# A change to a kernel

A Trainium2 kernel in raw Bass. Each change is traced through the code before it is run; then its result is given, and at the end why.

## The inputs

From the reference program:

~~~python
kernel_name = 'mk_xattn_seq_d4_seqx_r8_8b941d'
~~~

The reference program's inputs, by name, type and shape:

~~~text
x: float32 [8, 256, 256]
ctx_1024: float32 [8, 1601, 128]
pos_1xS: int32 [1, 256]
mask_BxS_ik0: int32 [8, 256]
mask_BxS2_bk0: bool [8, 1601]
L0_xattn_ln_in_w: float32 [256]
L0_xattn_ln_post_attn_w: float32 [256]
L0_xattn_ln_post_cross_w: float32 [256]
L0_xattn_v_qkv: float32 [256, 768]
L0_xattn_l_qkv: float32 [256, 768]
L0_xattn_v_dense: float32 [256, 256]
L0_xattn_l_dense: float32 [256, 256]
L0_xattn_cq_w: float32 [256, 128]
L0_xattn_ckv_w: float32 [128, 256]
L0_xattn_cdense_w: float32 [128, 256]
L0_xattn_v_gate: float32 [256, 688]
L0_xattn_v_up: float32 [256, 688]
L0_xattn_v_down: float32 [688, 256]
L0_xattn_l_gate: float32 [256, 688]
L0_xattn_l_up: float32 [256, 688]
L0_xattn_l_down: float32 [688, 256]
L1_xattn_ln_q_g: float32 [256]
L1_xattn_ln_q_b: float32 [256]
L1_xattn_Wq: float32 [256, 1024]
L1_xattn_Wkv: float32 [128, 2048]
L1_xattn_Wo: float32 [1024, 256]
L1_xattn_attn_gate: float32 [1]
L1_xattn_ln_ff_g: float32 [256]
L1_xattn_ln_ff_b: float32 [256]
L1_xattn_W1: float32 [256, 1024]
L1_xattn_W2: float32 [1024, 256]
L1_xattn_ff_gate: float32 [1]
L2_xattn_W_mem: float32 [256, 128]
L2_xattn_W_gate: float32 [256, 512]
L2_xattn_b_gate: float32 [256]
L2_xattn_norm_w: float32 [256]
L3_xattn_W_mem: float32 [256, 128]
L3_xattn_W_gate: float32 [256, 512]
L3_xattn_b_gate: float32 [256]
L3_xattn_norm_w: float32 [256]
~~~

## The kernel

This version passes the check below. Parts that the changes do not touch are left out, as marked.

~~~python
import numpy as np
import concourse.bass as bass
from concourse import mybir
from contextlib import ExitStack
F32, F32R, BF16 = mybir.dt.float32, mybir.dt.float32r, mybir.dt.bfloat16
I32, U8 = mybir.dt.int32, mybir.dt.uint8
ACT, ALU, AX = mybir.ActivationFunctionType, mybir.AluOpType, mybir.AxisListType
P = 128
B, S, D = 8, 256, 256
DC = D // P
C = 128
NK = 1601
KT = -(-NK // P)
KLAST = NK - (KT - 1) * P
NKP = NK + NK % 2
MW = -(-NKP // 4)
NC = 4
KCH = [(i * (NKP // 8 * 2), NKP // 8 * 2 if i < NC - 1 else NKP - i * (NKP // 8 * 2)) for i in range(NC)]
# ... lines 19 to 21 left out
NG = NH // 4
NP = NH // 2
# ... lines 24 to 42 left out
    def banks(self, name, n, width=512):
# ... lines 44 to 167 left out
    def values(self, sp, b):
        sp.dma_start(self.v[:, b % 2], self.v_d[b]).then_inc(self.v_loaded[b % 2], 16)
# ... lines 170 to 189 left out
        var_ready, ln_ready, rs_ready = ph.sem("var_ready"), ph.sem("ln_ready"), ph.sem("rs_ready")
# ... lines 191 to 193 left out
        v_ready, v_copied, v_set, out_free = (ph.sem(n) for n in ("v_ready", "v_copied", "v_set", "out_free"))
# ... lines 195 to 320 left out
PRIME = 4
# ... lines 322 to 324 left out
def counted(eng, sem, n):
    if isinstance(n, int) and n <= 0:
        return
    eng.wait_ge(sem, n + PRIME)
# ... lines 329 to 349 left out
def following(u, per):
    b, p, g, n = u
    if g + 1 < per:
        return b, p, g + 1, n + 1
    return None if isinstance(b, int) and b == B - 1 else (b + 1, 1 - p, 0, n + 1)
def self_attention(nc, c, ph, early, ahead_, out_d):
    with ph:
# ... lines 357 to 365 left out
        max_ready, maxed, negmax_ready, diag_ready = (ph.sem(n) for n in ("max_ready", "maxed", "negmax_ready", "diag_ready"))
        s0_ready, s1_ready, p0_ready, p1_ready = (ph.sem(n) for n in ("s0_ready", "s1_ready", "p0_ready", "p1_ready"))
        av_ready, av_copied, sum_ready, ln_ready, rsum_ready, out_ready = (
            ph.sem(n) for n in ("av_ready", "av_copied", "sum_ready", "ln_ready", "rsum_ready", "out_ready"))
        ROWS = (slice(0, 64), slice(64, P))
        def two_banks(ps, width):
            return ps[:].rearrange("p (i x) -> p i x", i=2)[:, :, 0:width]
        with nc.Block() as block:
# ... lines 374 to 408 left out
                def step(u, nxt):
                    b, p, g, n = u
                    pool.wait_ge(rsum_ready, n + 1 + PRIME)
                    pool.wait_ge(stored[g], b * 64 + PRIME)
                    nc.gpsimd.tensor_tensor(out[:, g], av[:, g % 2], rsum[:], ALU.mult).then_inc(out_ready, 1)
# ... lines 414 to 441 left out
            def _(dve):
# ... lines 443 to 461 left out
                def step(u, nxt):
                    if nxt and following(nxt, NG):
                        maxima(following(nxt, NG))
                each_unit(NG, ahead, step)
            @block.tensor
            def _(pe):
# ... lines 468 to 484 left out
                def scores(u, t):
                    b, p, g, n = u
                    lo, w = t * P, S - t * P
# ... lines 488 to 503 left out
                def values(u, t):
# ... lines 505 to 529 left out
                def step(u, nxt):
# ... lines 531 to 628 left out
def first_layer_output(nc, c, ph, early, ahead, x1_d, q_d):
    with ph:
# ... lines 631 to 637 left out
        ae0_ready, ae_ready, at_ready, x1_ready, sq_ready, var_ready, ln_ready, rs_ready, xn_ready = (
# ... lines 639 to 779 left out
def width(t):
    return P if t < KT - 1 else KLAST
class Cross0Early:
# ... lines 783 to 803 left out
    def context_chunk(self, nc, pool, c, b, p, i):
        keys, w = slice(KCH[i][0], KCH[i][0] + KCH[i][1]), KCH[i][1]
# ... lines 806 to 824 left out
def cross_attention_0(nc, src, c, ph, early, ahead_, out_d):
    with ph:
# ... lines 827 to 829 left out
        k_high = ph.sb("k_high", [P, 2, 2, 512], F32R)
        ks = ph.sb("ks", [P, NG, NKP], F32R)
        partmax, negmax = ph.sb("partmax", [P, 2, 2, 2, NC]), ph.sb("negmax", [P, 2, 4])
# ... lines 833 to 836 left out
        m_ps, s_ps, av_ps = ph.banks("m", 2, 1024), ph.banks("s", 3), ph.banks("av", 1)[0]
        stored, ln_ready = ph.sems2("stored"), ph.sem("ln_ready")
        kp_ready, k_high_ready, k_ready, vp_ready, cv_ready = (
            ph.sem(n) for n in ("kp_ready", "k_high_ready", "k_ready", "vp_ready", "cv_ready"))
        max_ready, maxed, negmax_ready, diag_ready, shift_ready, shifted = (
            ph.sem(n) for n in ("max_ready", "maxed", "negmax_ready", "diag_ready", "shift_ready", "shifted"))
        s_ready, probs_ready, probs_used, av_copied, sum_ready, rsum_ready, out_ready = (
            ph.sem(n) for n in ("s_ready", "probs_ready", "probs_used", "av_copied", "sum_ready", "rsum_ready", "out_ready"))
        NM = 4 * NC
        ROWS = (slice(0, 64), slice(64, P))
# ... lines 847 to 851 left out
        K_SET, K_SET_AHEAD, V_SET, SHIFT_SET, SUM_SET = (1, 1), (0, 1), (0, 1), 1, 1
        k_at, v_at, shift_at = {2: (0, 0), 3: (0, 1), 5: (1, 0), 6: (1, 1)}, 4, 11
        def tile(u, nxt, step):
            if step >= KT:
                u, step = nxt, step - KT
# ... lines 857 to 862 left out
        with nc.Block() as block:
            @block.sync
            def _(sp):
# ... lines 866 to 874 left out
                def step(u, nxt):
# ... lines 876 to 895 left out
            def _(pool):
                prime(pool, diag_ready, out_ready)
                def diagonals(u):
# ... lines 899 to 914 left out
                def step(u, nxt):
                    b, p, g, n = u
                    if nxt:
                        diagonals(nxt)
                    pool.wait_ge(rsum_ready, n + 1 + PRIME)
                    pool.wait_ge(stored[g % 2], (b * 2 + g // 2) * 64 + PRIME)
                    nc.gpsimd.tensor_tensor(out[:, g % 2], av[:], rsum[:], ALU.mult).then_inc(out_ready, 1)
                    if g == 0 and not (isinstance(b, int) and b == B - 1):
                        context_parts(b + 1, 1 - p)
                units(pool, NG, diagonals, step)
            @block.scalar
            def _(act):
# ... lines 927 to 936 left out
                def values(u, i):
# ... lines 938 to 964 left out
                def inverse_sum(u):
                    b, p, g, n = u
                    act.wait_ge(ln_ready, n + 1 + PRIME)
                    act.wait_ge(out_ready, n + PRIME)
                    nc.scalar.activation(rsum[:], ln_sum[:], ACT.Exp, scale=-1.0).then_inc(rsum_ready, 1)
# ... lines 970 to 1007 left out
                def step(u, nxt):
                    for t in range(2, KT + 1):
                        beside(u, nxt, t)
                    if nxt:
                        beside(nxt, following(nxt, NG), 1, u)
                    else:
                        log_sum(u)
                        inverse_sum(u)
                units(act, NG, ahead, step)
            @block.vector
            def _(dve):
                prime(dve, k_ready, maxed, negmax_ready, shifted, av_copied)
                def k_half(u, i, h, sets=K_SET):
                    b, p, g, n = u
                    k0, w = KCH[2 * i + h]
# ... lines 1023 to 1025 left out
                def maxima(u, q, sets=M_SET):
                    b, p, g, n = u
                    (jt, i), w = divmod(q, NC), KCH[q % NC][1]
                    if q == 0:
                        dve.wait_ge(negmax_ready, n * 2 - 1 + PRIME)
                    dve.wait_ge(max_ready, n * NM + q + 1 + PRIME)
                    if q == 8:
                        dve.wait_ge(negmax_ready, n * 2 + PRIME)
                    nc.vector.tensor_reduce(partmax[:, :, jt // 2, jt % 2, i:i + 1], m_pair(sets[q], w), AX.X, ALU.max
                                            ).then_inc(maxed, 1)
                def negative_maxima(u, j):
                    b, p, g, n = u
                    dve.wait_ge(maxed, n * NM + 8 * j + 8 + PRIME)
# ... lines 1039 to 1041 left out
                def add_shift(u):
                    b, p, g, n = u
                    dve.wait_ge(shift_ready, n + 1 + PRIME)
                    nc.vector.tensor_tensor(qd[:, g].rearrange("p j s -> p (j s)"), m_ps[SHIFT_SET][:, 0:2 * S],
                                            qd[:, g].rearrange("p j s -> p (j s)"), ALU.add).then_inc(shifted, 1)
                def copy_av(u):
                    b, p, g, n = u
                    dve.wait_ge(probs_used, (n + 1) * KT + PRIME)
                    dve.wait_ge(out_ready, n + PRIME)
                    nc.vector.tensor_copy(av[:], av_ps[:, 0:S]).then_inc(av_copied, 1)
# ... lines 1052 to 1071 left out
                def ahead(u):
                    second = following(u, NG)
# ... lines 1074 to 1088 left out
                def step(u, nxt):
                    for t in range(1, KT + 1):
                        beside(u, nxt, t)
                units(dve, NG, ahead, step)
            @block.tensor
            def _(pe):
                prime(pe, kp_ready, vp_ready, max_ready, shift_ready, s_ready, probs_used, sum_ready)
                pe.wait_ge(w_ready, 32)
                def k_chunk(u, i, h, sets=K_SET):
                    b, p, g, n = u
                    k0, w = KCH[2 * i + h]
                    if i == 0 and h == 0:
                        pe.wait_ge(wl_ready, 1)
                        pe.wait_ge(cl_ready, (b + 1) * NC + PRIME)
                    o, cols, keys = m_ps[sets[i]][:, h * 512:h * 512 + w], slice(g * P, (g + 1) * P), slice(k0, k0 + w)
                    nc.tensor.matmul(o, wk_hi[:, cols], c_hi[:, p, keys], start=True, stop=False)
                    nc.tensor.matmul(o, wk_hi[:, cols], c_lo[:, p, keys], start=False, stop=False)
                    nc.tensor.matmul(o, wk_lo[:, cols], c_hi[:, p, keys], start=False, stop=True).then_inc(kp_ready, 1)
# ... lines 1107 to 1113 left out
                def maxima(u, q, sets=M_SET):
# ... lines 1115 to 1117 left out
                    if q == 0:
                        pe.wait_ge(k_ready, (n + 1) * 4 + PRIME)
# ... lines 1120 to 1131 left out
                def scores(of_tile):
                    (b, p, g, n), t = of_tile
                    w = width(t)
                    if t == 0:
                        pe.wait_ge(shifted, n + 1 + PRIME)
                    for r in range(2):
                        k = g * KT * 2 + 2 * t + r
                        pe.wait_ge(probs_ready, b * NG * KT * 2 + (k - 2 if k > 2 else (-1, 0, 0)[k]) + PRIME)
                        nc.tensor.matmul(s_ps[bank(of_tile, r)][0:w], ks[ROWS[r], g, t * P:t * P + w], qd[ROWS[r], g],
                                         start=True, stop=True).then_inc(s_ready, 1)
                def values(of_tile):
                    (b, p, g, n), t = of_tile
                    w = width(t)
                    pe.wait_ge(probs_ready, (n * KT + t + 1) * 2 + PRIME)
# ... lines 1146 to 1152 left out
                def max_item(nxt, after, q):
                    n = nxt[3]
                    if q == 11 and nxt[2] == 0:
                        pe.wait_ge(cv_ready, nxt[0] * 2 + 1 + PRIME)
                    elif q == 15 and after:
                        pe.wait_ge(k_ready, after[3] * 4 + 4 + PRIME)
                    elif q == 15:
                        pe.wait_ge(ln_ready, n - 1 + PRIME)
                    else:
                        pe.wait_ge(maxed, n * NM + FREED[q] + PRIME)
                    maxima(nxt, q)
                def max_after_item(nxt, after, q):
                    if q < 2:
                        pe.wait_ge(maxed, nxt[3] * NM + 15 + q + PRIME)
                    elif q == 4:
                        pe.wait_ge(shifted, nxt[3] + 1 + PRIME)
                    else:
                        pe.wait_ge(maxed, after[3] * NM + FREED[q] + PRIME)
                    maxima(after, q)
                def key_item(nxt, after, i, h):
                    if i == 0 and h == 0:
                        pe.wait_ge(ln_ready, nxt[3] - 1 + PRIME)
                    elif i == 1 and nxt[2] == 0 and h == 0:
                        pe.wait_ge(cv_ready, nxt[0] * 2 + 2 + PRIME)
                    elif i == 1 and nxt[2]:
                        pe.wait_ge(k_ready, after[3] * 4 + h + 1 + PRIME)
                    k_chunk(after, i, h)
# ... lines 1180 to 1187 left out
                def ahead(u):
                    second = following(u, NG)
# ... lines 1190 to 1194 left out
                    for q in range(NM):
                        if q > 1:
                            pe.wait_ge(maxed, q - 1 + PRIME)
                        maxima(u, q, M_SET_AHEAD)
                    for i in range(2):
                        pe.wait_ge(maxed, NM - 1 + i + PRIME)
# ... lines 1201 to 1207 left out
                    for q in range(1, 7):
                        if q == 1:
                            pe.wait_ge(shifted, 1 + PRIME)
                        else:
                            pe.wait_ge(maxed, NM + q - 1 + PRIME)
# ... lines 1213 to 1215 left out
                def step(u, nxt):
                    b, p, g, n = u
                    after = nxt and following(nxt, NG)
                    for t in range(1, KT + 1):
                        now = tile(u, nxt, t)
                        soon = tile(u, nxt, t + 1)
                        items = max_at.get(t, ()) if nxt else ()
                        later = max_after_at.get(t, ()) if after else ()
                        first = 1 if t < 11 else 0
                        if soon:
                            scores(soon)
                        for q in items[:1]:
                            max_item(nxt, after, q)
                        if nxt and t == shift_at:
                            pe.wait_ge(maxed, (after[3] * NM + 2 if after else nxt[3] * NM + 16) + PRIME)
                            shift(nxt)
                        if after and t in k_at:
                            key_item(nxt, after, *k_at[t])
                        for q in later[:first]:
                            max_after_item(nxt, after, q)
                        if now:
                            values(now)
                        for q in items[1:]:
                            max_item(nxt, after, q)
                        if nxt and nxt[2] == 0 and t == v_at:
                            pe.wait_ge(maxed, nxt[3] * NM + 11 + PRIME)
                            values_made(nxt, 0)
                            pe.wait_ge(k_ready, after[3] * 4 + 2 + PRIME)
# ... lines 1244 to 1247 left out
                    if after:
                        pe.wait_ge(maxed, after[3] * NM + 5 + PRIME)
                    elif nxt:
                        pe.wait_ge(shifted, nxt[3] + 1 + PRIME)
                    else:
                        pe.wait_ge(ln_ready, n + PRIME)
# ... lines 1254 to 1257 left out
                units(pe, NG, ahead, step)
def v_share(g):
    lo = (0, 4, 7, 10, 13)
    return range(lo[g % 4], lo[g % 4 + 1])
# ... lines 1262 to 1270 left out
def cross_attention_1(nc, c, ph, early, ahead_, masked_d, out_d):
    with ph:
# ... lines 1273 to 1275 left out
        k_hi, k_lo = ph.sb("k_hi", [P, 2, NKP], F32R), ph.sb("k_lo", [P, 2, NKP], F32R)
        q_hi, q_lo, shf = (ph.sb(n, [P, 2, S], F32R) for n in ("q_hi", "q_lo", "shf"))
        v = ph.sb("v", [P, 2, KT, 512])
        partmax, negmax = ph.sb("partmax", [P, 4, NC]), ph.sb("negmax", [P, 4])
# ... lines 1280 to 1285 left out
        s_ps, r_ps, av_ps = ph.banks("s", 2, 1024), ph.banks("r", 3), ph.banks("av", 1)[0]
        loaded, stored, chunk_loaded = ph.sems2("loaded"), ph.sems2("stored"), [ph.sem(f"chunk_loaded{i}") for i in range(NC - 1)]
        ln_ready, bias_ready = ph.sem("ln_ready"), ph.sem("bias_ready")
        w_hi_ready, w_lo_ready = ph.sem("w_hi_ready"), ph.sem("w_lo_ready")
        kp_ready, kh_ready, k_ready, vp_ready, v_ready, qh_ready, q_ready = (
            ph.sem(n) for n in ("kp_ready", "kh_ready", "k_ready", "vp_ready", "v_ready", "qh_ready", "q_ready"))
        max_ready, maxed, negmax_ready, diag_ready, shift_ready, shifted = (
            ph.sem(n) for n in ("max_ready", "maxed", "negmax_ready", "diag_ready", "shift_ready", "shifted"))
        s_ready, probs_ready, probs_used, added, av_copied, sum_ready, rsum_ready, out_ready = (
            ph.sem(n) for n in ("s_ready", "probs_ready", "probs_used", "added", "av_copied", "sum_ready", "rsum_ready", "out_ready"))
# ... lines 1296 to 1307 stand in the diff
            b, p, g, n = u
# ... lines 1309 to 1317 stand in the diff
                return None
            return (half_batch[0] * 2 + half_batch[2]) * KT + share[j] + 1
        with nc.Block() as block:
            @block.sync
            def _(sp):
                prime(sp, *stored)
                def load(b, p):
                    counted(sp, probs_used, (b - 1) * NP * KT + EARLY - PRIME)
# ... lines 1326 to 1331 left out
                def ahead(u):
                    for i, (k0, width_) in enumerate(KCH):
                        keys = slice(k0, k0 + width_)
                        for part, dst in enumerate((c_hi, c_lo)):
                            sp.dma_start(dst[:, 0, keys].bitcast(F32), masked_d[0, :, part, keys]
                                         ).then_inc(chunk_loaded[i] if i < NC - 1 else loaded[0], 16)
                def step(u, nxt):
                    b, p, g, n = u
                    after = nxt and following(nxt, NP)
# ... lines 1341 to 1351 left out
                units(sp, NP, ahead, step)
# ... lines 1353 to 1355 left out
            def _(pool):
                prime(pool, added, added, q_ready, out_ready)
                def queries_low(u):
                    b, p, g, n = u
                    pool.wait_ge(qh_ready, n + 1 + PRIME)
                    nc.gpsimd.tensor_tensor(q_lo[:, g % 2], qp[:, g % 2], q_hi[:, g % 2], ALU.subtract).then_inc(q_ready, 1)
                def add(u, t):
                    b, p, g, n = u
                    w = width(t)
                    pool.wait_ge(probs_ready, n * KT + t + 1 + PRIME)
# ... lines 1366 to 1369 left out
                    slot = g * KT + t
                    left = probs[:, (slot - 1) % NPB] if t == 1 else acc[0:w, g % 2]
                    nc.gpsimd.tensor_tensor(acc[0:w, g % 2], left, probs[0:w, slot % NPB], ALU.add).then_inc(added, 1)
# ... lines 1373 to 1378 left out
                def step(u, nxt):
                    for t in range(4, KT):
                        add(u, t)
                    if nxt:
                        if following(nxt, NP):
                            queries_low(following(nxt, NP))
                        for t in range(1, 4):
                            add(nxt, t)
                    result(u)
                def ahead(u):
                    queries_low(u)
                    queries_low(following(u, NP))
                    for t in range(1, 4):
                        add(u, t)
                units(pool, NP, ahead, step)
            @block.scalar
            def _(act):
                act.preload_act_table_set(EXP_LN)
                prime(act, kh_ready, v_ready, probs_ready, av_copied, ln_ready, rsum_ready)
                act.wait_ge(w_ready, 16)
# ... lines 1399 to 1410 stand in the diff
                    n = (b * 2 + h) * KT + t
                    act.wait_ge(vp_ready, n + 1 + PRIME)
# ... lines 1413 to 1427 stand in the diff
                    b, p, g, n = u
                    act.wait_ge(probs_used, (n + 1) * KT + EARLY)
                    act.wait_ge(out_ready, n + PRIME)
                    nc.scalar.activation(av[:], av_ps[:, 0:S], ACT.Copy).then_inc(av_copied, 1)
                def inverse_sum(u):
                    b, p, g, n = u
                    act.wait_ge(sum_ready, n + 1 + PRIME)
                    nc.scalar.activation(ln_sum[:], r_ps[SUM_BANK][:, 0:S], ACT.Ln).then_inc(ln_ready, 1)
                    act.wait_ge(ln_ready, n + 1 + PRIME)
                    act.wait_ge(out_ready, n + PRIME)
                    nc.scalar.activation(rsum[:], ln_sum[:], ACT.Exp, scale=-1.0).then_inc(rsum_ready, 1)
# ... lines 1439 to 1480 stand in the diff
                prime(dve, k_ready, qh_ready, maxed, negmax_ready, diag_ready, shifted)
                for part in range(2):
                    cols = slice(part * NP * P, (part + 1) * NP * P)
                    dve.wait_ge(w_hi_ready, part + 1)
                    nc.vector.tensor_tensor(w_lo[:, cols], w[:, cols], w_hi[:, cols], ALU.subtract).then_inc(w_lo_ready, 1)
                def queries(u):
                    b, p, g, n = u
                    if g == 0:
                        counted(dve, probs_ready, (b - 1) * NP * KT)
                        nc.vector.tensor_scalar(bias[:, p], c["key_bias"][:, b, :], 1.0, None, ALU.mult).then_inc(bias_ready, 1)
                    dve.wait_ge(q_loaded[g % 2], (b * (NP // 2) + g // 2 + 1) * 16)
# ... lines 1492 to 1511 stand in the diff
                    dve.wait_ge(maxed, (n + 1) * NM + PRIME)
                    dve.wait_ge(diag_ready, n + PRIME)
                    nc.vector.tensor_reduce(negmax[:], partmax[:], AX.X, ALU.max, negate=True).then_inc(negmax_ready, 1)
                    dve.wait_ge(negmax_ready, n + 1 + PRIME)
                    dve.wait_ge(shift_ready, n + PRIME)
                    nc.vector.tensor_tensor(diag[:].rearrange("p j (t s) -> p (j t) s", t=2),
                                            c["ident"][:].unsqueeze(1).to_broadcast([P, 4, P]),
                                            negmax[:].unsqueeze(2).to_broadcast([P, 4, P]), ALU.mult).then_inc(diag_ready, 1)
                def copy_shift(u):
                    b, p, g, n = u
                    dve.wait_ge(shift_ready, n + 1 + PRIME)
                    nc.vector.tensor_copy(shf[:, g % 2], r_ps[SHIFT_BANK][:, 0:S]).then_inc(shifted, 1)
                def ahead(u):
# ... lines 1525 to 1563 stand in the diff
                        pe.wait_ge(chunk_loaded[i], 32)
                    elif i == 0 or isinstance(n, int) and n == 0:
# ... lines 1566 to 1572 stand in the diff
                def v_tile(hb, t, ps):
                    b, p, h = hb
                    w = width(t)
                    pe.wait_ge(loaded[p], half(b, p) * 32 + 32)
                    pe.wait_ge(w_lo_ready, 2)
                    o, cols, keys = ps[0:w], slice(NP * P + h * 512, NP * P + h * 512 + 512), slice(t * P, t * P + w)
# ... lines 1579 to 1585 stand in the diff
                    if q % 4 == 0:
# ... lines 1587 to 1593 stand in the diff
                    pe.wait_ge(diag_ready, n + 1 + PRIME)
                    for h in range(2):
                        last = nc.tensor.matmul(r_ps[SHIFT_BANK][:, 0:S], c["sel_r"][:, 2 * h], diag[:, h],
                                                start=(h == 0), stop=(h == 1))
                    last.then_inc(shift_ready, 1)
# ... lines 1599 to 1612 stand in the diff
                            nc.tensor.matmul(o[h], k_hi[ROWS[h], x, keys], q_lo[ROWS[h], x], start=False, stop=False)
                        for h in range(2):
                            nc.tensor.matmul(o[h], k_lo[ROWS[h], x, keys], q_hi[ROWS[h], x], start=False, stop=False)
# ... lines 1616 to 1624 stand in the diff
                            pe.wait_ge(v_ready, (b * 2 + g // 4 + 1) * KT + PRIME)
                            pe.wait_ge(av_copied, n + PRIME)
                        for h in range(2):
                            d0 = g % 4 * P + h * XHD
# ... lines 1629 to 1631 left out
                def sums(u):
                    b, p, g, n = u
                    pe.wait_ge(added, (n + 1) * (KT - 1) + EARLY)
                    for h in range(2):
                        last = nc.tensor.matmul(r_ps[SUM_BANK][h * XHD:(h + 1) * XHD, 0:S], c["ones"][:, 0:XHD], acc[:, g % 2, h],
                                                start=True, stop=True)
                    last.then_inc(sum_ready, 1)
                def ahead(u):
                    second = following(u, NP)
# ... lines 1641 to 1743 stand in the diff
        self.src, self.cross_d, self.x1_d = src, cross_d, x1_d
        self.wa, self.w_gate = ph.sb("wa", [P, D]), ph.sb("wi0", [P, DC, -(-FF0 // P) * P])
        self.at, self.x1 = ph.sb("at", [P, 2, S]), ph.sb("x1", [P, 2, DC, S])
# ... lines 1747 to 1753 left out
def first_layer_tail(nc, src, c, ph, early, ahead_, masked_d, x3_d, q_d):
# ... lines 1755 to 1757 left out
    with ph:
# ... lines 1759 to 1768 left out
        in_ps, out_ps, at_ps, stat_ps, pr_ps = (
            ph.banks("in", 3), ph.banks("out", 1)[0], ph.banks("at", 1)[0], ph.banks("stat", 1)[0], ph.banks("pr", 2))
        VAR_C, VAR_A = slice(0, S), slice(S, 2 * S)
# ... lines 1772 to 1787 left out
        with nc.Block() as block:
            @block.sync
            def _(sp):
                for k, n in enumerate(("v_up", "l_gate", "l_up")):
# ... lines 1792 to 1794 left out
                for e, n in enumerate(("v_down", "l_down")):
# ... lines 1796 to 2046 left out
def second_layer_tail(nc, src, c, ph, early, ahead_, x5_d, q_d):
    KH = FF1 // P
    NH_ = KH // 2
    with ph:
# ... lines 2051 to 2062 left out
        attended, x4_ready, mean_ready, xc_ready, sq_ready, var_ready, ln_ready, rs_ready, xs_ready, xn_ready = (
# ... lines 2064 to 2255 left out
class MemoryEarly:
# ... lines 2257 to 2275 left out
    def keys(self, sp, b):
# ... lines 2277 to 2279 left out
    def values(self, sp, b):
        sp.dma_start(self.cn[:, b % 4], self.src["ctx_n"][b]).then_inc(self.values_loaded[b % 4], 16)
# ... lines 2282 to 2289 left out
def memory_layers(nc, src, c, ph, early, out_d):
# ... lines 2291 to 2293 left out
    SLOTS = [range(t, min(t + 2, KT)) for t in range(0, KT, 2)]
    NS = len(SLOTS)
    NM = 2 * NC
    with ph:
# ... lines 2298 to 2302 left out
        partmax, negmax = ph.sb("partmax", [P, 2, NC]), ph.sb("negmax", [P, 2])
# ... lines 2304 to 2310 left out
        s_ps, max_ps, av_ps = ph.banks("s", 3), ph.banks("max", 2), ph.banks("av", 1)[0]
        g0_ps, g1_ps = ph.banks("g0", 1)[0], ph.banks("g1", 1)[0]
        b_ready, stored = ph.sem("b_ready"), ph.sems2("stored")
        max_ready, maxed, negmax_ready, diag_ready = (
            ph.sem(n) for n in ("max_ready", "maxed", "negmax_ready", "diag_ready"))
        s_ready, probs_ready, probs_used, added, av_copied = (
            ph.sem(n) for n in ("s_ready", "probs_ready", "probs_used", "added", "av_copied"))
        sum_ready, ln_ready, rsum_ready, mem_ready, mcp_ready, mc_ready, gp_ready, e_ready = (
# ... lines 2319 to 2333 left out
        with nc.Block() as block:
# ... lines 2335 to 2402 left out
            def _(act):
# ... lines 2404 to 2413 left out
                def exponential(j, s):
# ... lines 2415 to 2423 left out
                def copy_av(j):
                    act.wait_ge(probs_used, (j + 1) * NS)
                    wait(act, mem_ready, j)
                    nc.scalar.activation(av[:], av_ps[:, 0:S], ACT.Copy).then_inc(av_copied, 1)
                def inverse_sum(j):
                    act.wait_ge(sum_ready, j + 1)
                    nc.scalar.activation(ln_sum[:], g1_ps[:, 0:S], ACT.Ln).then_inc(ln_ready, 1)
                    act.wait_ge(ln_ready, j + 1)
                    wait(act, mem_ready, j)
                    nc.scalar.activation(rsum[:], ln_sum[:], ACT.Exp, scale=-1.0).then_inc(rsum_ready, 1)
# ... lines 2434 to 2487 left out
            def _(dve):
                for k in range(2):
                    nc.vector.tensor_scalar(neg_b[:, k], c[layers[k] + "_bgate"][:], -1.0, None, ALU.mult).then_inc(b_ready, 1)
                def maxima(j, m):
                    if m == 0:
                        wait(dve, negmax_ready, j)
                    dve.wait_ge(max_ready, j * NM + m + 1)
                    nc.vector.tensor_reduce(partmax[:, m // NC, m % NC:m % NC + 1], max_ps[m % 2][:, 0:KCH[m % NC][1]], AX.X, ALU.max
                                            ).then_inc(maxed, 1)
                def diagonals(j):
# ... lines 2498 to 2543 left out
            def _(pe):
                def maxima(j, m):
                    layer, b = ORDER[j]
                    k0, w = KCH[m % NC]
# ... lines 2548 to 2555 left out
                def scores(j, s):
# ... lines 2557 to 2569 left out
                def values(j, s):
# ... lines 2571 to 2810 left out
    for width in (SHD, CHD):
# ... lines 2812 to 2834 left out
~~~

## The check

Each version is built for the chip and then run in the instruction-level simulator with its race detector on. The run must end, and the outputs must be finite and agree with the reference within bounds. A version can fail by a data race, a semaphore race, a deadlock, NaN or inf, wrong values, a read of memory that it has not written, or a refusal by the build. The simulator fills memory that was never written with NaN and refuses most reads of bytes that still belong to an earlier tile.

## Change 1, to the kernel above

~~~diff
--- before.py
+++ after.py
@@ -1296,12 +1296,12 @@
         NM = 4 * NC
         EARLY = 2 * PRIME
         ROWS = (slice(0, 64), slice(64, P))
-        SETS = [range(t, min(t + 2, KT)) for t in range(0, KT, 2)]
-        NS = len(SETS)
-        K_BANK, V_BANK, SHIFT_BANK, SUM_BANK = (2, 1, 0, 2), (0, 2, 0, 1), 1, 1
-        MAX_BANK = (0, 1, 2, 0, 2, 0, 1, 2, 1, 2, 0, 1, 0, 1, 2, 0)
-        SETS_READ = (2, 4, 5, 7)
-        v_at, k_at = {1: (0,), 4: (1,), 6: (2, 3)}, {2: 0, 3: 1, 4: 2, 5: 3}
+        SETS = [range(lo, hi) for lo, hi in ((0, 2), (2, 4), (4, 6), (6, 7), (7, 9), (9, 10), (10, 12), (12, 13))]
+        GROUPS = [range(0, 4), range(4, 7), range(7, 10), range(10, 13)]
+        NS, NQ = len(SETS), len(GROUPS)
+        K_BANK, V_BANK, SHIFT_BANK, SUM_BANK = (1, 1, 1, 1), 2, 0, 0
+        MAX_BANK = (0, 1, 2, 0) * 4
+        K_BANK_AHEAD, MAX_BANK_AHEAD = (2, 1, 0, 2), (0, 1, 2, 0, 2, 0, 1, 2, 1, 2, 0, 1, 0, 1, 2, 0)
         def ahead_bank(t):
             return s_ps[t // 2 % 2][:, t % 2 * 512:t % 2 * 512 + 512]
         def next_half(u):
@@ -1309,9 +1309,9 @@
             if g < NP // 2:
                 return b, p, 1
             return None if isinstance(b, int) and b == B - 1 else (b + 1, 1 - p, 0)
-        def value_tiles(u, s):
+        def value_tile(u, j):
             half_batch, share = next_half(u), v_share(u[2])
-            return [(half_batch, share[j], j) for j in v_at.get(s, ()) if j < len(share)] if half_batch else []
+            return (half_batch, share[j]) if half_batch and j < len(share) else None
         def value_count(u, j):
             half_batch, share = next_half(u), v_share(u[2])
             if half_batch is None or j >= len(share):
@@ -1399,12 +1399,12 @@
                 for part in range(2):
                     cols = slice(part * NP * P, (part + 1) * NP * P)
                     nc.scalar.activation(w_hi[:, cols], w[:, cols], ACT.Copy).then_inc(w_hi_ready, 1)
-                def k_high(u, i):
+                def k_high(u, i, banks=K_BANK):
                     b, p, g, n = u
                     k0, w = KCH[i]
                     act.wait_ge(kp_ready, n * NC + i + 1 + PRIME)
-                    counted(act, s_ready, (n - 2) * NS + SETS_READ[i])
-                    nc.scalar.activation(k_hi[:, g % 2, k0:k0 + w], r_ps[K_BANK[i]][:, 0:w], ACT.Copy).then_inc(kh_ready, 1)
+                    counted(act, s_ready, (n - 2) * NS + 2 * i + 2)
+                    nc.scalar.activation(k_hi[:, g % 2, k0:k0 + w], r_ps[banks[i]][:, 0:w], ACT.Copy).then_inc(kh_ready, 1)
                 def v_tile(hb, t, ps):
                     b, p, h = hb
                     w = width(t)
@@ -1413,15 +1413,16 @@
                     if t == 0:
                         counted(act, probs_used, (b * 2 + h - 1) * 4 * KT + EARLY - PRIME)
                     nc.scalar.activation(v[0:w, h, t], ps[0:w], ACT.Copy).then_inc(v_ready, 1)
-                def exponential(u, t):
-                    b, p, g, n = u
-                    w, number, s = width(t), n * KT + t, t // 2
+                def exponential(u, s, t):
+                    b, p, g, n = u
+                    w, number = width(t), n * KT + t
                     if t == 0 and g == 0:
                         act.wait_ge(bias_ready, b + 1)
                     act.wait_ge(s_ready, n * NS + s + 1 + PRIME)
                     act.wait_ge(probs_used, number - NPB + 1 + EARLY)
                     act.wait_ge(added, n * (KT - 1) + (t - NPB + 1 if t < NPB else max(t - NPB, 1)) + EARLY)
-                    src_ = s_ps[(g * NS + s) % 2][0:w].rearrange("p (h x) -> p h x", h=2)[:, :, t % 2 * S:t % 2 * S + S]
+                    k = t - SETS[s][0]
+                    src_ = s_ps[s % 2][0:w].rearrange("p (h x) -> p h x", h=2)[:, :, k * S:k * S + S]
                     nc.scalar.activation(probs[0:w, (g * KT + t) % NPB], src_, ACT.Exp,
                                          scale=XHD ** -0.5, bias=bias[0:w, p, t:t + 1]).then_inc(probs_ready, 1)
                 def copy_av(u):
@@ -1439,42 +1440,35 @@
                 def ahead(u):
                     second = following(u, NP)
                     for i in range(NC):
-                        k_high(u, i)
+                        k_high(u, i, K_BANK_AHEAD)
                     for t in range(KT):
                         v_tile((0, 0, 0), t, ahead_bank(t))
-                    for i in range(3):
-                        k_high(second, i)
-                    for t in SETS[0]:
-                        exponential(u, t)
-                    k_high(second, 3)
-                def slot(u, nxt, s):
+                    for i in range(NC):
+                        k_high(second, i, K_BANK_AHEAD)
+                def phase(u, nxt, k, before):
                     after = nxt and following(nxt, NP)
-                    made = value_tiles(u, s)
-                    if s == NS - 1:
-                        for hb, t, j in made:
-                            v_tile(hb, t, r_ps[V_BANK[j]])
-                    if s + 1 < NS:
-                        for t in SETS[s + 1]:
-                            exponential(u, t)
-                    elif nxt:
-                        for t in SETS[0]:
-                            exponential(nxt, t)
-                    if after and s in k_at:
-                        k_high(after, k_at[s])
-                    if s < NS - 1:
-                        for hb, t, j in made:
-                            v_tile(hb, t, r_ps[V_BANK[j]])
-                    if s == NS - 1:
+                    for s in (2 * k, 2 * k + 1):
+                        for t in SETS[s]:
+                            exponential(u, s, t)
+                    if after:
+                        k_high(after, k)
+                    made = value_tile(u, k)
+                    if made:
+                        v_tile(*made, r_ps[V_BANK])
+                    if before:
+                        copy_av(before)
+                        inverse_sum(before)
+                def step(u, nxt):
+                    for k in range(1, NQ):
+                        phase(u, nxt, k, None)
+                    if nxt:
+                        phase(nxt, following(nxt, NP), 0, u)
+                    else:
                         copy_av(u)
-                def step(u, nxt):
-                    for s in range(1, NS):
-                        slot(u, nxt, s)
-                    if nxt:
-                        slot(nxt, following(nxt, NP), 0)
-                    inverse_sum(u)
+                        inverse_sum(u)
                 def start(u):
                     ahead(u)
-                    slot(u, following(u, NP), 0)
+                    phase(u, following(u, NP), 0, None)
                 units(act, NP, start, step)
             @block.vector
             def _(dve):
@@ -1492,20 +1486,20 @@
                     counted(dve, s_ready, (n - 1) * NS)
                     dve.wait_ge(q_ready, n - 1 + PRIME)
                     nc.vector.tensor_copy(q_hi[:, g % 2], qp[:, g % 2]).then_inc(qh_ready, 1)
-                def k_low(u, i):
+                def k_low(u, i, banks=K_BANK):
                     b, p, g, n = u
                     k0, w = KCH[i]
                     dve.wait_ge(kh_ready, n * NC + i + 1 + PRIME)
-                    nc.vector.tensor_tensor(k_lo[:, g % 2, k0:k0 + w], r_ps[K_BANK[i]][:, 0:w],
+                    nc.vector.tensor_tensor(k_lo[:, g % 2, k0:k0 + w], r_ps[banks[i]][:, 0:w],
                                             k_hi[:, g % 2, k0:k0 + w], ALU.subtract).then_inc(k_ready, 1)
-                def maxima(u, q):
+                def maxima(u, q, banks=MAX_BANK):
                     b, p, g, n = u
                     i, th = divmod(q, 4)
                     m = th % 2 * 2 + th // 2
                     if q == 0:
                         dve.wait_ge(negmax_ready, n + PRIME)
                     dve.wait_ge(max_ready, n * NM + q + 1 + PRIME)
-                    nc.vector.tensor_reduce(partmax[:, m, i:i + 1], r_ps[MAX_BANK[q]][:, 0:KCH[i][1]], AX.X, ALU.max
+                    nc.vector.tensor_reduce(partmax[:, m, i:i + 1], r_ps[banks[q]][:, 0:KCH[i][1]], AX.X, ALU.max
                                             ).then_inc(maxed, 1)
                 def diagonals(u):
                     b, p, g, n = u
@@ -1525,39 +1519,33 @@
                     second = following(u, NP)
                     queries(u)
                     for i in range(NC):
-                        k_low(u, i)
+                        k_low(u, i, K_BANK_AHEAD)
                     for q in range(NM):
-                        maxima(u, q)
+                        maxima(u, q, MAX_BANK_AHEAD)
                     diagonals(u)
                     copy_shift(u)
-                    for i in range(3):
-                        k_low(second, i)
                     queries(second)
-                    k_low(second, 3)
+                    for i in range(NC):
+                        k_low(second, i, K_BANK_AHEAD)
                 def step(u, nxt):
                     if not nxt:
                         return
-                    b, p, g, n = u
                     after = following(nxt, NP)
-                    for q in range(0, 12):
-                        maxima(nxt, q)
-                    if after:
-                        k_low(after, 0)
-                    for q in range(12, 16):
-                        maxima(nxt, q)
-                    diagonals(nxt)
-                    if after:
-                        k_low(after, 1)
-                        k_low(after, 2)
+                    for k in range(NQ):
+                        for q in range(4 * k, 4 * k + 4):
+                            maxima(nxt, q)
+                        if k == NQ - 1:
+                            diagonals(nxt)
+                        if after:
+                            k_low(after, k)
                     copy_shift(nxt)
                     if after:
-                        k_low(after, 3)
                         queries(after)
                 units(dve, NP, ahead, step)
             @block.tensor
             def _(pe):
                 prime(pe, kp_ready, vp_ready, max_ready, shift_ready, s_ready, probs_used, probs_used, sum_ready)
-                def k_chunk(u, i):
+                def k_chunk(u, i, banks=K_BANK):
                     b, p, g, n = u
                     k0, w = KCH[i]
                     if isinstance(n, int) and n == 0 and i < NC - 1:
@@ -1566,7 +1554,7 @@
                         pe.wait_ge(loaded[p], half(b, p) * 32 + 32)
                     if i == 0:
                         pe.wait_ge(w_lo_ready, 1)
-                    o, cols, keys = r_ps[K_BANK[i]][:, 0:w], slice(g * P, g * P + P), slice(k0, k0 + w)
+                    o, cols, keys = r_ps[banks[i]][:, 0:w], slice(g * P, g * P + P), slice(k0, k0 + w)
                     nc.tensor.matmul(o, w_hi[:, cols], c_hi[:, p, keys], start=True, stop=False)
                     nc.tensor.matmul(o, w_hi[:, cols], c_lo[:, p, keys], start=False, stop=False)
                     nc.tensor.matmul(o, w_lo[:, cols], c_hi[:, p, keys], start=False, stop=True).then_inc(kp_ready, 1)
@@ -1579,7 +1567,7 @@
                     nc.tensor.matmul(o, c_hi[:, p, keys], w_hi[:, cols], start=True, stop=False)
                     nc.tensor.matmul(o, c_hi[:, p, keys], w_lo[:, cols], start=False, stop=False)
                     nc.tensor.matmul(o, c_lo[:, p, keys], w_hi[:, cols], start=False, stop=True).then_inc(vp_ready, 1)
-                def maxima(u, q):
+                def maxima(u, q, banks=MAX_BANK):
                     b, p, g, n = u
                     (i, th), (k0, w) = divmod(q, 4), KCH[q // 4]
                     t, h = divmod(th, 2)
@@ -1587,7 +1575,7 @@
                         pe.wait_ge(kh_ready, n * NC + i + 1 + PRIME)
                     if q == 0:
                         pe.wait_ge(qh_ready, n + 1 + PRIME)
-                    nc.tensor.matmul(r_ps[MAX_BANK[q]][:, 0:w], q_hi[ROWS[h], g % 2, t * P:(t + 1) * P],
+                    nc.tensor.matmul(r_ps[banks[q]][:, 0:w], q_hi[ROWS[h], g % 2, t * P:(t + 1) * P],
                                      k_hi[ROWS[h], g % 2, k0:k0 + w], start=True, stop=True).then_inc(max_ready, 1)
                 def shift(u):
                     b, p, g, n = u
@@ -1599,14 +1587,14 @@
                 def scores(u, s):
                     b, p, g, n = u
                     x = g % 2
-                    pe.wait_ge(probs_ready, n * KT + (2 * s - 2 if s else -1) + PRIME)
+                    pe.wait_ge(probs_ready, n * KT + (SETS[s - 2][-1] + 1 if s > 1 else s - 1) + PRIME)
                     if s == 0:
                         pe.wait_ge(shifted, n + 1 + PRIME)
                         pe.wait_ge(q_ready, n + 1 + PRIME)
                         pe.wait_ge(k_ready, (n + 1) * NC + PRIME)
-                    for t in SETS[s]:
+                    for k, t in enumerate(SETS[s]):
                         w, keys = width(t), slice(t * P, t * P + width(t))
-                        o = [s_ps[(g * NS + s) % 2][0:w, h * 512 + t % 2 * S:h * 512 + t % 2 * S + S] for h in range(2)]
+                        o = [s_ps[s % 2][0:w, h * 512 + k * S:h * 512 + k * S + S] for h in range(2)]
                         for h in range(2):
                             nc.tensor.matmul(o[h], k_hi[ROWS[h], x, keys], q_hi[ROWS[h], x], start=True, stop=False)
                         for h in range(2):
@@ -1616,9 +1604,9 @@
                         for h in range(2):
                             last = nc.tensor.matmul(o[h], c["ones_r"][ROWS[h], 0:w], shf[ROWS[h], x], start=False, stop=True)
                     last.then_inc(s_ready, 1)
-                def values(u, s):
-                    b, p, g, n = u
-                    for t in SETS[s]:
+                def values(u, k):
+                    b, p, g, n = u
+                    for t in GROUPS[k]:
                         w = width(t)
                         pe.wait_ge(probs_ready, n * KT + t + 1 + PRIME)
                         if t == 0:
@@ -1641,103 +1629,84 @@
                     for i in range(NC):
                         if i == 3:
                             pe.wait_ge(k_ready, 1 + PRIME)
-                        k_chunk(u, i)
+                        k_chunk(u, i, K_BANK_AHEAD)
                     for q in range(NM):
                         if q < 3:
                             pe.wait_ge(k_ready, (3, 2, 4)[q] + PRIME)
                         else:
                             pe.wait_ge(maxed, MAX_FREED[q] + PRIME)
-                        maxima(u, q)
+                        maxima(u, q, MAX_BANK_AHEAD)
                         if q < KT:
                             if q > 3:
                                 pe.wait_ge(v_ready, q - 3 + PRIME)
                             v_tile((0, 0, 0), q, ahead_bank(q))
                     pe.wait_ge(maxed, 15 + PRIME)
-                    k_chunk(second, 0)
+                    k_chunk(second, 0, K_BANK_AHEAD)
+                    k_chunk(second, 1, K_BANK_AHEAD)
                     pe.wait_ge(maxed, NM + PRIME)
                     shift(u)
                     pe.wait_ge(shifted, 1 + PRIME)
-                    k_chunk(second, 1)
-                    k_chunk(second, 2)
+                    k_chunk(second, 2, K_BANK_AHEAD)
+                    pe.wait_ge(k_ready, NC + 1 + PRIME)
+                    k_chunk(second, 3, K_BANK_AHEAD)
                     pe.wait_ge(v_ready, KT + PRIME)
-                    scores(u, 0)
-                    pe.wait_ge(k_ready, NC + 1 + PRIME)
-                    k_chunk(second, 3)
                 MAX_FREED = {3: 1, 4: 3, 5: 4, 6: 2, 7: 5, 8: 7, 9: 8, 10: 6, 11: 9, 12: 11, 13: 12, 14: 10, 15: 13}
-                def max_pair(u, nxt, j, before):
-                    n = nxt[3]
-                    for q in (2 * j, 2 * j + 1):
-                        if q == 0:
-                            pe.wait_ge(k_ready, n * NC + 3 + PRIME)
-                            if before and value_count(before, 2) is not None:
-                                pe.wait_ge(v_ready, value_count(before, 2) + PRIME)
-                        elif q == 1:
-                            pe.wait_ge(shifted, n + PRIME)
-                            if before and value_count(before, 3) is not None:
-                                pe.wait_ge(v_ready, value_count(before, 3) + PRIME)
-                        elif q == 2:
-                            pe.wait_ge(k_ready, n * NC + 4 + PRIME)
-                        else:
-                            pe.wait_ge(maxed, n * NM + MAX_FREED[q] + PRIME)
-                        if q == 6:
-                            pe.wait_ge(ln_ready, n - 1 + PRIME)
-                        if q == 10 and value_count(u, 0) is not None:
-                            pe.wait_ge(v_ready, value_count(u, 0) + PRIME)
-                        if q == 14 and following(nxt, NP):
-                            pe.wait_ge(k_ready, (n + 1) * NC + 1 + PRIME)
-                        maxima(nxt, q)
-                def value_item(u, nxt, hb, t, j):
-                    if j < 2:
-                        pe.wait_ge(maxed, nxt[3] * NM + (6, 15)[j] + PRIME)
-                    elif j == 3:
-                        pe.wait_ge(shifted, nxt[3] + 1 + PRIME)
-                    elif following(nxt, NP):
-                        pe.wait_ge(k_ready, (nxt[3] + 1) * NC + 3 + PRIME)
-                    v_tile(hb, t, r_ps[V_BANK[j]])
-                def key_item(u, after, i):
-                    n = after[3] - 1
-                    if i < 3:
-                        pe.wait_ge(maxed, n * NM + (10, 14, 16)[i] + PRIME)
-                    elif value_count(u, 1) is not None:
-                        pe.wait_ge(v_ready, value_count(u, 1) + PRIME)
-                    k_chunk(after, i)
-                def slot(u, nxt, s, before):
+                def value_made(u, j):
+                    (b, p, h), t = value_tile(u, j)
+                    return (b * 2 + h) * KT + t + 1
+                def max_item(u, nxt, q, before):
+                    n, after, k = nxt[3], following(nxt, NP), q // 4
+                    if q == 0:
+                        pe.wait_ge(shifted, n + PRIME)
+                        pe.wait_ge(k_ready, (n + 1) * NC + PRIME)
+                    elif q == 2 and before and value_tile(before, NQ - 1):
+                        pe.wait_ge(v_ready, value_made(before, NQ - 1) + PRIME)
+                    elif q == 4:
+                        pe.wait_ge(ln_ready, n - 1 + PRIME)
+                    elif q % 4 == 1 and k and after:
+                        pe.wait_ge(k_ready, (n + 1) * NC + k + PRIME)
+                    elif q % 4 == 2 and k and value_tile(u, k - 1):
+                        pe.wait_ge(v_ready, value_made(u, k - 1) + PRIME)
+                    elif q > 2:
+                        pe.wait_ge(maxed, n * NM + (q, q - 3, q - 3, q - 2)[q % 4] + PRIME)
+                    maxima(nxt, q)
+                def phase(u, nxt, k, before):
                     after = nxt and following(nxt, NP)
-                    if nxt and s < 4:
-                        max_pair(u, nxt, 2 * s, before)
-                    if s == NS - 1:
-                        for hb, t, j in value_tiles(u, s):
-                            value_item(u, nxt, hb, t, j)
-                    if s + 1 < NS:
-                        scores(u, s + 1)
-                    elif nxt:
-                        scores(nxt, 0)
-                    if nxt and s < 4:
-                        max_pair(u, nxt, 2 * s + 1, before)
-                    if nxt and s == 5:
-                        if after:
-                            pe.wait_ge(k_ready, after[3] * NC + 2 + PRIME)
+                    if nxt:
+                        max_item(u, nxt, 4 * k, before)
+                        max_item(u, nxt, 4 * k + 1, before)
+                    scores(u, 2 * k)
+                    if nxt:
+                        max_item(u, nxt, 4 * k + 2, before)
+                        max_item(u, nxt, 4 * k + 3, before)
+                    scores(u, 2 * k + 1)
+                    if after:
+                        pe.wait_ge(maxed, nxt[3] * NM + 4 * k + 2 + PRIME)
+                        k_chunk(after, k)
+                    made = value_tile(u, k)
+                    if made:
+                        pe.wait_ge(maxed, nxt[3] * NM + 4 * k + 3 + PRIME)
+                        v_tile(*made, r_ps[V_BANK])
+                    if nxt and k == NQ - 1:
                         shift(nxt)
-                    if after and s in k_at:
-                        key_item(u, after, k_at[s])
-                    if s < NS - 1:
-                        for hb, t, j in value_tiles(u, s):
-                            value_item(u, nxt, hb, t, j)
-                    values(u, s)
-                    if s == 0 and before:
+                    if k:
+                        values(u, k - 1)
+                    elif before:
+                        values(before, NQ - 1)
                         if nxt:
-                            pe.wait_ge(maxed, nxt[3] * NM + 2 + PRIME)
+                            pe.wait_ge(maxed, nxt[3] * NM + 4 + PRIME)
                         sums(before)
                 def step(u, nxt):
-                    for s in range(1, NS):
-                        slot(u, nxt, s, None)
+                    for k in range(1, NQ):
+                        phase(u, nxt, k, None)
                     if nxt:
-                        slot(nxt, following(nxt, NP), 0, u)
+                        phase(nxt, following(nxt, NP), 0, u)
                     else:
+                        values(u, NQ - 1)
                         sums(u)
                 def start(u):
                     ahead(u)
-                    slot(u, following(u, NP), 0, None)
+                    phase(u, following(u, NP), 0, None)
                 units(pe, NP, start, step)
 class Tail0Early:
     def __init__(self, ph, src, cross_d, x1_d):
~~~

### Trace

1. Hunks in order.
- Constants: `SETS` becomes 8 sets, `GROUPS` 4 groups. `r_ps` banks become K=1, V=2, shift/sum=0, and maxima `(0, 1, 2, 0) * 4`. The old K and maxima tables stay as `*_AHEAD`.
- `value_tile` returns at most one V tile per phase.
- Scalar: `k_high` takes `banks` and waits on `s_ready` with `2 * i + 2`. `exponential` reads `s_ps[s % 2]`. `slot` becomes `phase`.
- Vector: `k_low` and `maxima` take `banks`. `queries(second)` moves ahead of the second unit's `k_low` calls. The step runs four maxima and then one `k_low`.
- Tensor: `scores` gets new waits and slots, and `values` goes by group. `max_item` replaces `max_pair`. `max_item` and `phase` hold the new waits on `maxed`, `k_ready`, `v_ready` and `ln_ready`.

2. Shapes. KT = 13 and NKP = 1602, so the key chunks are 400, 400, 400, 402. `SETS` covers tiles 0-1, 2-3, 4-5, 6, 7-8, 9, 10-11, 12. `GROUPS` covers 0-3, 4-6, 7-9, 10-12, so sets 2k and 2k+1 form group k. The V shares are 4, 3, 3, 3 tiles, which sum to 13, so every V tile is still made.

3. Is `k_hi` overwritten while scores read it? `k_high(after, i)` waits for `(n - 2) * NS + 2 * i + 2`. Chunk 0 touches tiles 0-3, which are sets 0-1. Chunk 1 (400-799) touches tiles 3-6, through set 3. Chunk 2 (800-1199) touches tiles 6-9, through set 5. Chunk 3 touches tiles 9-12, through set 7. The counts 2, 4, 6, 8 match, and `k_low` follows through `kh_ready`.

4. Are the score slots reused early? NS = 8 is even, so `s % 2` alternates across units as well. Set 0 waits for `n * KT - 1`, which is tile 11 of the previous unit, the end of set 6. Set 1 waits for tile 12. Set 2 waits for SETS[0][-1] + 1 = 2, and set 7 for SETS[5][-1] + 1 = 10. Each wait covers the slot's previous reader. A set holds at most two tiles, so `k * S` stays within 512 columns per half.

5. Ahead part, `r_ps`. Chunks 0 and 1 of `second` write banks 2 and 1 after `maxed` 15. The last ahead maxima on those banks are q14 and q13, both read. `shift` writes bank 0 after `maxed` 16. Chunk 2 writes bank 0 after `shifted` 1. Chunk 3 writes bank 2 after `k_ready` NC + 1. All are ordered. `queries(second)` only needs zero counts above the primed values, so its move blocks nothing.

6. Bank 1 in a middle trip. q(4k+1) is followed by `k_chunk(after, k)`, which waits for `4 * k + 2`, the read of q(4k+1). The next q(4k+5) waits for `(n + 1) * NC + k` with the new k, so the chunk's low part has been read. Without `after` it falls to `q - 3`, e.g. q5 waits for 2 reads, which is q1. q1 itself waits for all of its unit's `k_ready`.

7. Bank 2. The V tile waits for `4 * k + 3`, the read of q(4k+2). The next q(4k+6) waits for that tile's `v_ready`. With no tile, q6 waits for `q - 3` = 3 reads, again through q2. q2 with no earlier V tile has `shifted` n from q0. DVE copies the shift after `diagonals`, which waited for all maxima of the previous unit.

8. Bank 0 in a steady step. Its order is q0, q3, `sums(before)`, q4, q7, q8, q11, q12, q15, shift. q3 waits for 1 read (q0). `sums(before)` waits for `nxt[3] * NM + 4`, through q3's read. q4 waits for `ln_ready` at n - 1, the Ln read of those sums. q7 waits for 5 (q4), q8 for 8 (q7), q12 for 12. q15 waits for 13, and `shift` has `diag_ready`. The steady chain is complete, but q4 relies on `sums` for q3's read.

9. Does that hold on the first trip? `start` calls `phase(u, following(u, NP), 0, None)` with u = 0 and nxt = 1. It issues q0 to q3 of unit 1 on banks 0, 1, 2, 0. The next waits are `maxed` 16 + 2 before `k_chunk` and 16 + 3 before `v_tile`, both plus PRIME. q3's read is increment 16 + 4. `elif before:` is false, so `sums` and its wait for +4 are skipped.

10. The next phase is k = 1 of `step`, with n = 1. `max_item` q4 takes the branch `elif q == 4: pe.wait_ge(ln_ready, n - 1 + PRIME)`, i.e. PRIME. `prime(act, ... ln_ready ...)` already gives that. The general wait `n * NM + q`, which would be 20 + PRIME, sits in a later `elif` and is not reached. `maxima` adds only `kh_ready` at 1 * 4 + 1 + 1, met during `ahead`.

11. Can something else order it? `scores(u, 1)` waits for `probs_ready`, which comes from ScalarE, and ScalarE does not wait on `maxed`. `k_chunk` and `v_tile` wait on loads and weight semaphores. So PE may write `r_ps[0]` for q4 while VectorE's `tensor_reduce` of q3 still reads it. Only `maxed` 20 + PRIME reports that read. The intervening V matmuls take time but order nothing. The Trainium skill's PSUM page says TensorE writing and VectorE reading one bank and quadrant together is a collision, so bank safety needs a semaphore. The removed `max_pair` used `MAX_FREED` for q ≥ 3 and kept `ln_ready` as a separate wait.

12. Other hangs. ScalarE in phase k produces its exponentials before `k_high` and the V copy, while PE waits for that V copy before `values(u, k)`. For k = 1, tile 6 needs at most 4 used tiles if NPB ≥ 3. k = 2 and k = 3 need the same bound. NPB's line is left out. `copy_av(before)` follows PE's `values(before, 3)`, with no cycle seen. VectorE takes each `k_low` after the four maxima that PE issued earlier, so that order is consistent too.

13. Weighing. The steady state is ordered everywhere traced. The first q4 after `start` has no edge from the q3 read of the same bank, whatever the timing. A race detector that goes by ordering should report it early in this phase. The remaining doubt is a detector sensitive only to actual overlap. The forecast is a data race on `r_ps[0]`.

Verdict before the run: it fails with a data race (chance of passing: 10 in 100).

### Result

The version failed with a data race.

~~~text
PsumBankConflict: PSUM bank conflict (core 0): PE WRITE(cross1_r0) and the earlier DVE READ(cross1_r0) both use PSUM bank 4, partitions 0-31, and nothing orders them: the earlier instruction is DVE instruction #1516 and engine PE is only synchronized with DVE instructions through #1515.
Prior Instruction I-23030 : DVE TensorReduce wait:S[cross1_max_ready]>=R[DVE_tmp_23027] out=[dt.float32@cross1_partmax_set+12:[[16, 128], [1, 1]]] in=[dt.float32@cross1_r0_set:[[512, 128], [1, 400]]] op=AluOpType.max axis=AxisListType.X  update:S[cross1_maxed]++1
Current Instruction I-25805 :  PE Matmult wait:S[cross1_kh_ready]>=R[PE_tmp_25802] out=[dt.float32@cross1_r0_set:[[512, 128], [1, 400]]] in=[dt.float32r@cross1_k_hi_set+2002:[[3204, 64], [1, 400]], dt.float32r@cross1_q_hi_set+256:[[512, 64], [1, 128]]] start_tensor_calc=True stop_tensor_calc=True tile_size=(64, 128) tile_position=(0, 0)  update:S[cross1_max_ready]++1
~~~

## Trying a fix

Steps 9 to 11 found it. DVE #1516 is unit 1's q3 read of `cross1_r0`. PE's write takes `k_hi` at offset 2002 = 1602 + 400, chunk 1 of slot 1, so it is q4. Its `ln_ready` branch must also wait for four `maxed` reads of the unit.

~~~diff
--- before.py
+++ after.py
@@ -1663,4 +1663,5 @@
                         pe.wait_ge(v_ready, value_made(before, NQ - 1) + PRIME)
                     elif q == 4:
+                        pe.wait_ge(maxed, n * NM + 4 + PRIME)
                         pe.wait_ge(ln_ready, n - 1 + PRIME)
                     elif q % 4 == 1 and k and after:
~~~

The count `n * NM + 4 + PRIME` is reached by VectorE's read of q3, and PE has issued q3 before it waits, so no cycle arises. `ln_ready` still guards the sums. Later units already meet the same count before `sums(before)`. The other bank handovers recount as ordered. What remains is a fault that the early stop hid, such as one resting on the left-out value of NPB or the loads. Chance of passing: 84 in 100.

The patched version passed the check.

The pass confirms that waiting for q3's read at q4 removes the conflict and brings no deadlock here; the patched version was not run on a chip. The patch cures the fault. From the second step's q4 on, `sums(before)` has already waited for the same count, so order is added only on the first trip, and no part of the change is given up. The printed lines show no second place to mend.

## Why change 1 failed

The rule that decides the case is the one step 11 takes from the Trainium skill's PSUM page: a semaphore must keep a TensorE write apart from a VectorE read of the same bank and quadrant. Before the change, the q ≥ 3 wait in `max_pair` supplied it even without `sums`. On a chip nothing orders the two either. An overlap there raises `PSUM_COLLISION` and can corrupt the maxima. Whether timing makes them overlap was not run.

The trace in hindsight. The forecast was right. Steps 9 and 10 decided it.

Step 11 says "Only `maxed` 20 + PRIME reports that read". Later VectorE increments follow it too, such as `k_low(after, 0)` bringing `k_ready` to 9 + PRIME, but PE first waits for that at q5, after q4. The race stands. Step 5 is wrong that `queries(second)` needs only zero counts above the primed values: it also waits for 16 on `q_loaded[1]`, a load. Step 6 says that q1 itself waits for `k_ready`; q1 has no such wait, but PE makes it at q0, just before. Step 12 leaves out k = 0: `scores(u, 3)` waits for tile 3's exponential before `values(u, 0)` runs, so the order needs NPB ≥ 4, not only 3.

The result settles step 13's doubt, as the message complains that nothing orders the two accesses. The patched version, differing by the one wait, bears out the ordered steady state and step 12's finding of no hang, which rested on an assumed NPB because its line is left out.

To carry over. When an if/elif chain picks one wait per bank reuse, check that a special branch does not hide the reader's release, and run the first trip where optional work such as `sums(before)` and its waits is skipped while primed semaphores already pass.
